# Overlapping-window attention with relative position terms, then an fp8 feed-forward

A Trainium2 kernel in raw Bass, and a series of changes to it. Each change is traced through the code, then its result is given.

The two images are cut into 64 strips, and for each strip the kernel runs a layer norm, projections, windowed softmax attention, an output projection with residual, and a feed-forward in four chunks of 512 tokens. Strip 0 is prepared ahead of a hardware loop; each trip then finishes strip `i` while it prepares strip `i + 1`. The tensor engine writes the eight PSUM banks, the scalar engine makes fp16 high parts and exponentials, the vector engine makes low parts, maxima and sums, the gpsimd engine shares the subtractions, and the sync engine moves data. Most hand-overs are semaphores whose awaited count is computed by `nth(strip, per_strip, k)`. The output buffer `y_sb` has two slots, each with its own `f_stored` semaphore.

## The inputs

The reference program's inputs, by name, type and shape:

~~~text
x: float32 [2, 96, 256, 256]
L0_conv_qkv_w: float32 [288, 96]
L0_conv_qkv_b: float32 [288]
L0_conv_proj_w: float32 [96, 96]
L0_conv_proj_b: float32 [96]
L0_conv_rel_height: float32 [23, 16]
L0_conv_rel_width: float32 [23, 16]
L0_ffn_W1: float32 [384, 96]
L0_ffn_b1: float32 [384]
L0_ffn_W2: float32 [96, 384]
L0_ffn_b2: float32 [96]
~~~

## The kernel

This version passes the check below.

~~~python
from contextlib import ExitStack
import concourse.bass as bass
from concourse import mybir
F32, F16, BF16, F8 = mybir.dt.float32, mybir.dt.float16, mybir.dt.bfloat16, mybir.dt.float8e5
ALU, ACT, AX = mybir.AluOpType, mybir.ActivationFunctionType, mybir.AxisListType
C = 96
H, DH = 6, 16
WS, PAD, OWS = 8, 2, 12
IMG, BATCH = 256, 2
NW = IMG // WS
STRIPS = BATCH * IMG // WS
TOK = NW * WS * WS
KW = IMG + 8
KT = OWS * KW
WIN = OWS * WS
N = 512
HID = 384
MC = HID // 128
SCALE = DH ** -0.5
R_LH, R_LW, R_MASK, R_MAX, R_ALL = 48, 72, 104, 106, 108
VG = 66
LN1_N = [min(N, KT - c * N) for c in range(-(-KT // N))]
NL = len(LN1_N)
NQ = TOK // N
NP = NQ + NL + 2 * NQ
PAIRS = NW // 2
VC = NW // 4 + PAIRS // 4
def metaformer(nc, x_strips, x_valid, wq_rows, w_qkv, rel_w, rel_h, w_proj, b_proj, w1t, b1, w2t, b2,
               k_const, q_const, ident_d, center_d, mean_d, y_strips):
    ctx = ExitStack()
    with ctx:
        def sb(name, shape, dt):
            return ctx.enter_context(nc.sbuf_tensor(name, shape, dt))
        def sem(name):
            return ctx.enter_context(nc.semaphore(name))
        q_stack = sb("q_stack", [128, H, TOK], F16)
        k_stack = sb("k_stack", [128, H, KT], F16)
        x_in = sb("x_in", [C, KT], F32)
        x_res = sb("x_res", [C, TOK], F32)
        x_hi = sb("x_hi", [C + 1, KT], F16)
        x_lo = sb("x_lo", [C + 1, KT], F16)
        arena = sb("arena", [128, 4 * TOK // 2 * 2 - TOK + KT], F32)
        a16 = arena[:, :].bitcast(F16)
        q_hi, q_lo = a16[:, 0:TOK], a16[:, TOK:2 * TOK]
        lh_hi, lh_lo = a16[:, 2 * TOK:3 * TOK], a16[:, 3 * TOK:4 * TOK]
        lw_hi, lw_lo = a16[:, 4 * TOK:5 * TOK], a16[:, 5 * TOK:6 * TOK]
        k_hi, k_lo = a16[:, 6 * TOK:6 * TOK + KT], a16[:, 6 * TOK + KT:6 * TOK + 2 * KT]
        PN = 3 * H * 64
        p32 = [arena[:, s * PN:(s + 1) * PN] for s in range(2)]
        p_lo = [arena[:, 2 * PN + s * PN // 2:2 * PN + (s + 1) * PN // 2].bitcast(F16) for s in range(2)]
        oT = arena[:, 3 * PN:3 * PN + TOK].rearrange("p (j t) -> p j t", t=128)
        v_main = sb("v_main", [128, NW, 3, VG], F16)
        v_left = sb("v_left", [128, PAIRS, 3, VG], F16)
        o_sum = sb("o_sum", [128, 2, 6, DH], F32)
        r_den = sb("r_den", [128, 2, 6], F32)
        o_sb = sb("o_sb", [128, NW, 64], F32)
        mx = sb("mx", [128, H, PAIRS], F32)
        nm_hi = sb("nm_hi", [C, 128], F16)
        nm_lo = sb("nm_lo", [C, 128], F16)
        sq = sb("sq", [C, 2, N], F32)
        lnv = sb("lnv", [C, N], F32)
        rstd = sb("rstd", [C, 2, N], F32)
        xn = sb("xn", [C, 2, N], F32)
        t8 = sb("t8", [C, 2, N], F8)
        h16 = sb("h16", [128, MC, N], F16)
        r16 = sb("r16", [128, MC, N], F16)
        h8 = sb("h8", [128, 2, MC, N], F8)
        y16 = sb("y16", [C, N], F16)
        z16 = sb("z16", [C, N], F16)
        y_sb = sb("y_sb", [C, 2, N], F32)
        wq_r = sb("wq_r", [C, C + 1], F32)
        wqkv = sb("wqkv", [C + 1, 3 * C], F32)
        wqkv_hi = sb("wqkv_hi", [C + 1, 3, C], F16)
        wqkv_lo = sb("wqkv_lo", [C + 1, 3, C], F16)
        wlw_hi = sb("wlw_hi", [C + 1, 2 * WS, C], F16)
        wlw_lo = sb("wlw_lo", [C + 1, 2 * WS, C], F16)
        wlh_hi = sb("wlh_hi", [C + 1, WS, H * OWS], F16)
        wlh_lo = sb("wlh_lo", [C + 1, WS, H * OWS], F16)
        wp = sb("wp", [128, 2, C], F32)
        bp = sb("bp", [C, 1], F32)
        w1q = sb("w1q", [C, HID], F8)
        w2q = sb("w2q", [128, MC, C], F8)
        b8 = sb("b8", [128, MC + 1], F8)
        bq = sb("bq", [128, MC + 1], F32)
        ident = sb("ident", [128, 128], F32)
        center = sb("center", [C, C], F32)
        mean = sb("mean", [C, C], F32)
        eps = sb("eps", [C, 2], F32)
        st_w1, st_w2 = arena[0:C, 0:HID], arena[:, HID:HID + MC * C]
        st_b = arena[:, 1024:1024 + MC + 1]
        st_rw = arena[0:C, 2048:2048 + 2 * WS * C]
        st_rh = arena[0:C, 4096:4096 + WS * H * OWS]
        ps = ctx.enter_context(nc.psum_tensor("ps", [128, 8, N], F32))
        w_loaded, w_zero, w_scaled, w_folded, w_hi, w_ready = map(
            sem, ("w_loaded", "w_zero", "w_scaled", "w_folded", "w_hi", "w_ready"))
        x_loaded, valid_loaded, xres_copied = map(sem, ("x_loaded", "valid_loaded", "xres_copied"))
        ln_xc, ln_sq, ln_var, ln_log, ln_rstd, ln_xn, ln_hi, ln_lo = map(
            sem, ("ln_xc", "ln_sq", "ln_var", "ln_log", "ln_rstd", "ln_xn", "ln_hi", "ln_lo"))
        pj_psum, pj_hi, pj_lo = map(sem, ("pj_psum", "pj_hi", "pj_lo"))
        q_stacked, k_stacked, lh_stacked, lw_stacked, nm_stacked = map(
            sem, ("q_stacked", "k_stacked", "lh_stacked", "lw_stacked", "nm_stacked"))
        s_psum, exp_done, plo_pool, plo_dve, pv_psum, pv_sum, pv_out = map(
            sem, ("s_psum", "exp_done", "plo_pool", "plo_dve", "pv_psum", "pv_sum", "pv_out"))
        oT_psum, oT_done, op_psum, res_done = map(sem, ("oT_psum", "oT_done", "op_psum", "res_done"))
        f_xc, f_sq, f_var, f_log, f_rstd, f_t8, f_h, f_h16, f_r16, f_h8, f_y, f_y16, f_z16, f_out = map(
            sem, ("f_xc", "f_sq", "f_var", "f_log", "f_rstd", "f_t8", "f_h", "f_h16", "f_r16", "f_h8", "f_y",
                  "f_y16", "f_z16", "f_out"))
        f_stored = sem("f_stored_even"), sem("f_stored_odd")
        v_psum, v_hi, v_lo = map(sem, ("v_psum", "v_hi", "v_lo"))
        mx_psum, mx_done, mT_psum, nm_hi_done, nm_lo_done = map(
            sem, ("mx_psum", "mx_done", "mT_psum", "nm_hi_done", "nm_lo_done"))
        block = ctx.enter_context(nc.Block())
        def nth(strip, per_strip, k):
            return strip * per_strip + k
        def queries(t):
            return t.rearrange("p (b r c) -> p b r c", r=OWS, c=2)[:, 1:1 + NW * WS // 2, PAD:PAD + WS, :]
        xh_q, xl_q = queries(x_hi[:, :]), queries(x_lo[:, :])
        res_out = x_res[:, :].rearrange("c (g k w t) -> c g w k t", g=2, w=2, t=64)
        N_LOADS = 15
        def own_wait(engine):
            engine.wait_ge(w_loaded, 16 * N_LOADS)
        STACK = dict(q=3 * H, k=3 * H, lh=2 * H, lw=2 * H)
        @block.sync
        def _(sp):
            for dst, src in ((wq_r[:, :], wq_rows), (wqkv[:, :], w_qkv), (st_rw, rel_w), (st_rh, rel_h),
                             (wp[0:48, :, :], w_proj), (wp[64:112, :, :], w_proj), (bp[:, :], b_proj),
                             (st_w1, w1t), (st_w2, w2t), (st_b[:, 0:MC], b1), (st_b[0:C, MC:MC + 1], b2),
                             (ident[:, :], ident_d), (center[:, :], center_d), (mean[:, :], mean_d),
                             (x_hi[C:C + 1, :], x_valid[0, :, :])):
                sp.dma_start(dst, src).then_inc(w_loaded, 16)
            sp.dma_start(x_in[:, :], x_strips[0, :, :]).then_inc(x_loaded, 16)
            for h in range(H):
                sp.dma_start(k_stack[R_LH:R_ALL, h, :], k_const).then_inc(k_stacked, 16)
                sp.dma_start(q_stack[R_MASK:R_MAX, h, :], q_const).then_inc(q_stacked, 16)
            def stack_parts(a):
                for name, done, chunk0, chunks, width, lands in (
                        ("q", q_stacked, 0, NQ, DH, ((q_hi, q_stack, 0), (q_lo, q_stack, 16), (q_hi, q_stack, 32))),
                        ("k", k_stacked, NQ, NL, DH, ((k_hi, k_stack, 0), (k_hi, k_stack, 16), (k_lo, k_stack, 32))),
                        ("lh", lh_stacked, NQ + NL, NQ, OWS, ((lh_hi, q_stack, R_LH), (lh_lo, q_stack, R_LH + OWS))),
                        ("lw", lw_stacked, 2 * NQ + NL, NQ, DH, ((lw_hi, q_stack, R_LW), (lw_lo, q_stack, R_LW + DH)))):
                    sp.wait_ge(pj_lo, nth(a, NP, chunk0 + chunks))
                    for part, stack, row in lands:
                        for h in range(H):
                            sp.dma_start(stack[row:row + width, h, :], part[width * h:width * (h + 1), :])\
                              .then_inc(done, 16)
            def store(i):
                for f in range(NQ):
                    sp.wait_ge(f_out, nth(i, NQ, f + 1))
                    sp.dma_start(y_strips[i, :, f * N:(f + 1) * N], y_sb[:, f % 2, :]).then_inc(f_stored[f % 2], 16)
            def load_next(a):
                sp.wait_ge(xres_copied, nth(a, 1, 1))
                sp.dma_start(x_in[:, :], x_strips[a + 1, :, :]).then_inc(x_loaded, 16)
                sp.wait_ge(v_psum, nth(a, VC, VC))
                sp.dma_start(x_hi[C:C + 1, :], x_valid[a + 1, :, :]).then_inc(valid_loaded, 16)
            def stack_max(a):
                sp.wait_ge(nm_lo_done, nth(a, 1, 1))
                for row, part in ((R_MAX, nm_hi), (R_MAX + 1, nm_lo)):
                    sp.dma_start(q_stack[row:row + 1, :, :].rearrange("o h (j t) -> o (h j) t", t=128), part[:, :])\
                      .then_inc(nm_stacked, 16)
            stack_parts(0)
            load_next(0)
            stack_max(0)
            with sp.Fori(0, STRIPS - 2) as i:
                stack_parts(i + 1)
                store(i)
                load_next(i + 1)
                stack_max(i + 1)
            stack_parts(STRIPS - 1)
            store(STRIPS - 2)
            stack_max(STRIPS - 1)
            store(STRIPS - 1)
            for stored in f_stored:
                sp.wait_ge(stored, 16 * (1 + NQ // 2 * STRIPS))
        @block.tensor
        def _(pe):
            mm = nc.tensor.matmul
            def three(out, w_h, w_l, x_h, x_l, data_stationary=False):
                pairs = ((w_h, x_h), (w_l, x_h), (w_h, x_l))
                for n, (w, x) in enumerate(pairs):
                    a, b = (x, w) if data_stationary else (w, x)
                    last = mm(out, a, b, start=n == 0, stop=n == 2)
                return last
            def setup():
                pe.wait_ge(w_loaded, 16 * N_LOADS)
                pe.wait_ge(w_scaled, 2)
                for c in range(2 * WS):
                    mm(ps[0:C + 1, c // 4, C * (c % 4):C * (c % 4 + 1)], wq_r[:, :], st_rw[:, c * C:(c + 1) * C],
                       start=True, stop=True)
                for c in range(WS):
                    w = H * OWS
                    last = mm(ps[0:C + 1, 4 + c // 4, w * (c % 4):w * (c % 4 + 1)], wq_r[:, :],
                              st_rh[:, c * w:(c + 1) * w], start=True, stop=True)
                last.then_inc(w_folded, 1)
                pe.wait_ge(w_ready, 1)
            def ln1(a, first=False):
                pe.wait_ge(x_loaded, 16 * nth(a, 1, 1))
                if not first:
                    pe.wait_ge(nm_lo_done, nth(a, 1, 0))
                for t in range(NL + 1):
                    if t < NL:
                        n = LN1_N[t]
                        if t >= 3:
                            pe.wait_ge(ln_xn, nth(a, NL, t - 2))
                        mm(ps[0:C, t % 3, 0:n], center[:, :], x_in[:, t * N:t * N + n], start=True, stop=True)\
                            .then_inc(ln_xc, 1)
                    if t >= 1:
                        c = t - 1
                        n = LN1_N[c]
                        pe.wait_ge(ln_sq, nth(a, NL, c + 1))
                        mm(ps[0:C, 3 + c % 3, 0:n], mean[:, :], sq[:, c % 2, 0:n], start=True, stop=True)\
                            .then_inc(ln_var, 1)
            def proj(a, first=False):
                pe.wait_ge(ln_hi, nth(a, NL, NL))
                pe.wait_ge(ln_lo, nth(a, NL, NL))
                if first:
                    pe.wait_ge(ln_xn, NL)
                else:
                    pe.wait_ge(valid_loaded, 16 * nth(a, 1, 0))
                    pe.wait_ge(res_done, nth(a - 1, 4, 4))
                for c in range(NP):
                    if c >= 8:
                        pe.wait_ge(pj_lo, nth(a, NP, c - 7))
                    b = c % 8
                    if c < NQ:
                        pairs = slice(32 * c, 32 * c + 32)
                        last = three(ps[0:C, b, :], wqkv_hi[:, 0, :], wqkv_lo[:, 0, :], xh_q[:, pairs], xl_q[:, pairs])
                    elif c < NQ + NL:
                        o = (c - NQ) * N
                        n = LN1_N[c - NQ]
                        last = three(ps[0:C, b, 0:n], wqkv_hi[:, 1, :], wqkv_lo[:, 1, :],
                                     x_hi[:, o:o + n], x_lo[:, o:o + n])
                    elif c < 2 * NQ + NL:
                        for k in range(2):
                            r = 2 * (c - NQ - NL) + k
                            last = three(ps[0:H * OWS, b, 256 * k:256 * k + 256], wlh_hi[:, r, :], wlh_lo[:, r, :],
                                         xh_q[:, :, r, :], xl_q[:, :, r, :])
                    else:
                        par, yc = divmod(c - 2 * NQ - NL, 2)
                        for k in range(4):
                            cl = WS * par + 2 * k + yc
                            x_h, x_l = (t[:, 4 * par + k:NW * 4:8, :, yc] for t in (xh_q, xl_q))
                            last = three(ps[0:C, b, 128 * k:128 * k + 128], wlw_hi[:, cl, :], wlw_lo[:, cl, :],
                                         x_h, x_l)
                    last.then_inc(pj_psum, 1)
            def val(a, first=False):
                if first:
                    pe.wait_ge(pj_lo, NP)
                else:
                    pe.wait_ge(f_y16, nth(a - 1, NQ, NQ))
                for c in range(VC):
                    if c >= 8:
                        pe.wait_ge(v_lo, nth(a, VC, c - 7))
                    for k in range(4):
                        out = ps[:, c % 8, C * k:C * k + C]
                        if c < NW // 4:
                            w = 4 * c + k
                            tiles = (out, 0, 128, w),
                        else:
                            w = 8 * (c - NW // 4) + 2 * k
                            tiles = (out[0:64, :], 128, 192, w), (out[64:128, :], 128, 192, w + 1)
                        for o, t0, t1, w in tiles:
                            keys = slice(WIN * w + t0, WIN * w + t1)
                            last = three(o, wqkv_hi[:, 2, :], wqkv_lo[:, 2, :], x_hi[:, keys], x_lo[:, keys],
                                         data_stationary=True)
                    last.then_inc(v_psum, 1)
            def maxima(a):
                pe.wait_ge(v_lo, nth(a, VC, VC))
                pe.wait_ge(q_stacked, 16 * (H + nth(a, STACK["q"], STACK["q"])))
                pe.wait_ge(k_stacked, 16 * (H + nth(a, STACK["k"], STACK["k"])))
                pe.wait_ge(lh_stacked, 16 * nth(a, STACK["lh"], STACK["lh"]))
                pe.wait_ge(lw_stacked, 16 * nth(a, STACK["lw"], STACK["lw"]))
                for j in range(PAIRS):
                    if j >= 4:
                        pe.wait_ge(mx_done, nth(a, PAIRS, j - 3))
                    for h in range(H):
                        for e in range(2):
                            w = 2 * j + e
                            last = mm(ps[64 * e:64 * e + 64, 2 * (j % 4) + h // 3, 144 * (h % 3):144 * (h % 3) + 144],
                                      q_stack[0:R_MAX, h, 64 * w:64 * w + 64],
                                      k_stack[0:R_MAX, h, WIN * w:WIN * w + OWS * OWS], start=True, stop=True)
                    last.then_inc(mx_psum, 1)
                pe.wait_ge(mx_done, nth(a, PAIRS, PAIRS))
                nc.tensor.transpose(ps[0:C, 0, 0:128], mx[:, :, :].rearrange("p h j -> p (h j)"), ident[:, :])\
                    .then_inc(mT_psum, 1)
            def scores(i, j):
                if j >= 2:
                    pe.wait_ge(exp_done, nth(i, PAIRS, j - 1))
                b = 3 * (j % 2)
                for e in range(2):
                    w = 2 * j + e
                    for h in range(H):
                        q = q_stack[0:R_ALL, h, 64 * w:64 * w + 64]
                        mm(ps[:, b + e, 64 * h:64 * h + 64], k_stack[0:R_ALL, h, WIN * w:WIN * w + 128], q,
                           start=True, stop=True)
                for h in range(H):
                    for e in range(2):
                        w = 2 * j + e
                        last = mm(ps[64 * e:64 * e + 64, b + 2, 64 * h:64 * h + 64],
                                  k_stack[0:R_ALL, h, WIN * w + 128:WIN * w + 192],
                                  q_stack[0:R_ALL, h, 64 * w:64 * w + 64], start=True, stop=True)
                last.then_inc(s_psum, 1)
            def values(i, j):
                pe.wait_ge(plo_pool, nth(i, PAIRS, j + 1))
                pe.wait_ge(plo_dve, nth(i, PAIRS, j + 1))
                if j >= 1:
                    pe.wait_ge(pv_sum, nth(i, PAIRS, j))
                hi = p32[j % 2].bitcast(BF16).rearrange("p (b n t) -> p b n t", b=3, t=2)[:, :, :, 1]
                lo = p_lo[j % 2].rearrange("p (b n) -> p b n", b=3)
                for e in range(2):
                    rows = slice(64 * e, 64 * e + 64)
                    for g in range(3):
                        out = ps[:, 6 + e, VG * g:VG * g + VG - 1]
                        heads = slice(128 * g, 128 * g + 128)
                        vm = v_main[:, 2 * j + e, g, 0:VG - 1]
                        vl = v_left[rows, j, g, 0:VG - 1]
                        mm(out, hi[:, e, heads], vm, start=True, stop=False)
                        mm(out, lo[:, e, heads], vm, start=False, stop=False)
                        mm(out, hi[rows, 2, heads], vl, start=False, stop=False)
                        last = mm(out, lo[rows, 2, heads], vl, start=False, stop=True)
                last.then_inc(pv_psum, 1)
            def attn(i):
                pe.wait_ge(nm_stacked, 32 * nth(i, 1, 1))
                for t in range(PAIRS + 1):
                    if t < PAIRS:
                        scores(i, t)
                    if t >= 1:
                        values(i, t - 1)
            def outp(i):
                for j in range(PAIRS):
                    pe.wait_ge(pv_out, nth(i, PAIRS, PAIRS))
                    last = nc.tensor.transpose(ps[:, j // 4, 128 * (j % 4):128 * (j % 4) + 128],
                                               o_sb[:, 2 * j:2 * j + 2, :].rearrange("p w c -> p (w c)"), ident[:, :])
                    if j % 4 == 3:
                        last.then_inc(oT_psum, 1)
                for g in range(2):
                    pe.wait_ge(oT_done, nth(i, 4, 2 * g + 2))
                    for e in range(2):
                        rows = slice(64 * e, 64 * e + 48)
                        for ab in range(2):
                            last = mm(ps[0:C, 4 + 2 * g + e, :], wp[rows, ab, :],
                                      oT[rows, 8 * g:8 * g + 8, 64 * ab:64 * ab + 64], start=ab == 0, stop=ab == 1)
                        last.then_inc(op_psum, 1)
            def ffn(i, first_wait):
                first_wait()
                for t in range(NQ + 3):
                    if t < NQ:
                        f = t
                        pe.wait_ge(res_done, nth(i, 4, 2 * (f // 2) + 2))
                        if f >= 2:
                            pe.wait_ge(f_t8, nth(i, NQ, f - 1))
                        mm(ps[0:C, f % 2, :], center[:, :], x_res[:, f * N:(f + 1) * N], start=True, stop=True)\
                            .then_inc(f_xc, 1)
                    if 0 <= t - 1 < NQ:
                        f = t - 1
                        pe.wait_ge(f_sq, nth(i, NQ, f + 1))
                        if f >= 1:
                            pe.wait_ge(f_log, nth(i, NQ, f))
                        mm(ps[0:C, 2, :], mean[:, :], sq[:, f % 2, :], start=True, stop=True).then_inc(f_var, 1)
                    if 0 <= t - 2 < NQ:
                        f = t - 2
                        own_wait(pe)
                        pe.wait_ge(f_t8, nth(i, NQ, f + 1))
                        if f >= 1:
                            pe.wait_ge(f_h16, nth(i, NQ, f))
                        for m in range(MC):
                            last = mm(ps[:, 3 + m, :], w1q[:, 128 * m:128 * m + 128], t8[:, f % 2, :],
                                      start=True, stop=True)
                        last.then_inc(f_h, 1)
                    if 0 <= t - 3 < NQ:
                        f = t - 3
                        own_wait(pe)
                        pe.wait_ge(f_h8, nth(i, NQ, f + 1))
                        if f >= 2:
                            pe.wait_ge(f_y16, nth(i, NQ, f - 1))
                        for m in range(MC):
                            last = mm(ps[0:C, 6 + f % 2, :], w2q[:, m, :], h8[:, f % 2, m, :],
                                      start=m == 0, stop=m == MC - 1)
                        last.then_inc(f_y, 1)
            setup()
            ln1(0, first=True)
            proj(0, first=True)
            val(0, first=True)
            maxima(0)
            with pe.Fori(0, STRIPS - 1) as i:
                ln1(i + 1)
                pe.wait_ge(ln_xn, nth(i + 1, NL, NL))
                attn(i)
                outp(i)
                proj(i + 1)
                ffn(i, lambda: pe.wait_ge(pj_lo, nth(i + 1, NP, NP)))
                val(i + 1)
                maxima(i + 1)
            pe.wait_ge(nm_lo_done, STRIPS)
            attn(STRIPS - 1)
            outp(STRIPS - 1)
            ffn(STRIPS - 1, lambda: pe.wait_ge(res_done, 4 * STRIPS))
        def proj_views(c):
            b = c % 8
            if c < NQ:
                s = slice(c * N, c * N + N)
                return ps[0:C, b, :], q_hi[0:C, s], q_lo[0:C, s]
            if c < NQ + NL:
                o, n = (c - NQ) * N, LN1_N[c - NQ]
                return ps[0:C, b, 0:n], k_hi[0:C, o:o + n], k_lo[0:C, o:o + n]
            if c < 2 * NQ + NL:
                r = 2 * (c - NQ - NL)
                rows = slice(0, H * OWS)
                return (ps[rows, b, :].rearrange("p (x b y) -> p x b y", x=2, y=2),
                        *(t[rows, :].rearrange("p (b x y) -> p x b y", x=WS, y=2)[:, r:r + 2]
                          for t in (lh_hi, lh_lo)))
            par, yc = divmod(c - 2 * NQ - NL, 2)
            return (ps[0:C, b, :].rearrange("p (k m x) -> p k m x", k=4, x=WS),
                    *(t[0:C, :].rearrange("p (m e k x y) -> p e y k m x", e=2, k=4, x=WS, y=2)[:, par, yc]
                      for t in (lw_hi, lw_lo)))
        def val_views(c):
            src = ps[:, c % 8, 0:4 * C].rearrange("p (g a d) -> p g a d", a=2, d=DH)
            if c < NW // 4:
                v = v_main[:, 4 * c:4 * c + 4, :, :]
            else:
                k = c - NW // 4
                v = v_left[:, 4 * k:4 * k + 4, :, :]
            v = v.rearrange("p w g n -> p (w g) n")
            hi, lo = (v[:, :, o:o + 48].rearrange("p g (a d) -> p g a d", d=DH)[:, :, 0:3:2, :] for o in (0, 16))
            return src, hi, lo
        def fold_views(c):
            if c < 4:
                s = slice(4 * c, 4 * c + 4)
                return (ps[0:C + 1, c, 0:4 * C].rearrange("p (k n) -> p k n", k=4), wlw_hi[:, s, :], wlw_lo[:, s, :])
            s = slice(4 * (c - 4), 4 * (c - 4) + 4)
            return (ps[0:C + 1, c, 0:4 * H * OWS].rearrange("p (k n) -> p k n", k=4), wlh_hi[:, s, :], wlh_lo[:, s, :])
        @block.scalar
        def _(act):
            copy = nc.scalar.copy
            activation = nc.scalar.activation
            def setup():
                nc.scalar.preload_act_table_set("natural_log_exp_and_others")
                act.wait_ge(w_loaded, 16 * N_LOADS)
                act.wait_ge(w_zero, 1)
                nc.scalar.mul(wq_r[:, :], wq_r[:, :], SCALE).then_inc(w_scaled, 1)
                nc.scalar.mul(wqkv[:, 0:C], wqkv[:, 0:C], SCALE).then_inc(w_scaled, 1)
                act.wait_ge(w_scaled, 2)
                copy(wqkv_hi[:, :, :].rearrange("p a n -> p (a n)"), wqkv[:, :]).then_inc(w_hi, 1)
                copy(w1q[:, :], st_w1, saturate=False).then_inc(w_hi, 1)
                copy(w2q[:, :, :].rearrange("p m n -> p (m n)"), st_w2, saturate=False).then_inc(w_hi, 1)
                copy(b8[:, 0:MC], st_b[:, 0:MC], saturate=False)
                copy(b8[0:C, MC:MC + 1], st_b[0:C, MC:MC + 1], saturate=False).then_inc(w_hi, 1)
                act.wait_ge(w_hi, 4)
                copy(bq[:, 0:MC], b8[:, 0:MC])
                copy(bq[0:C, MC:MC + 1], b8[0:C, MC:MC + 1]).then_inc(w_hi, 1)
                act.wait_ge(w_folded, 1)
                for c in range(6):
                    src, hi, _ = fold_views(c)
                    copy(hi, src).then_inc(w_hi, 1)
            def ln_rstd_of(var, n, e, slot, logged, made, v_log):
                activation(lnv[:, 0:n], var, ACT.Ln, bias=eps[:, e:e + 1]).then_inc(logged, 1)
                act.wait_ge(logged, v_log)
                activation(rstd[:, slot, 0:n], lnv[:, 0:n], ACT.Exp, scale=-0.5).then_inc(made, 1)
            def ln1(a):
                for t in range(NL + 2):
                    if t < NL:
                        n = LN1_N[t]
                        act.wait_ge(ln_xc, nth(a, NL, t + 1))
                        if t >= 2:
                            act.wait_ge(ln_var, nth(a, NL, t - 1))
                        activation(sq[:, t % 2, 0:n], ps[0:C, t % 3, 0:n], ACT.Square).then_inc(ln_sq, 1)
                    if 0 <= t - 1 < NL:
                        c = t - 1
                        n = LN1_N[c]
                        act.wait_ge(ln_var, nth(a, NL, c + 1))
                        if c >= 1:
                            act.wait_ge(ln_rstd, nth(a, NL, c))
                        if c >= 2:
                            act.wait_ge(ln_xn, nth(a, NL, c - 1))
                        ln_rstd_of(ps[0:C, 3 + c % 3, 0:n], n, 0, c % 2, ln_log, ln_rstd, nth(a, NL, c + 1))
                    if t >= 2:
                        c = t - 2
                        n = LN1_N[c]
                        act.wait_ge(ln_xn, nth(a, NL, c + 1))
                        copy(x_hi[0:C, c * N:c * N + n], xn[:, c % 2, 0:n]).then_inc(ln_hi, 1)
            def proj(a):
                for c in range(NP):
                    act.wait_ge(pj_psum, nth(a, NP, c + 1))
                    src, hi, _ = proj_views(c)
                    copy(hi, src).then_inc(pj_hi, 1)
            def val(a):
                for c in range(VC):
                    act.wait_ge(v_psum, nth(a, VC, c + 1))
                    src, hi, _ = val_views(c)
                    copy(hi, src).then_inc(v_hi, 1)
            def maxima(a, first=False):
                act.wait_ge(mT_psum, nth(a, 1, 1))
                if not first:
                    act.wait_ge(nm_stacked, 32 * nth(a, 1, 0))
                nc.scalar.mul(nm_hi[:, :], ps[0:C, 0, 0:128], -1.0).then_inc(nm_hi_done, 1)
            def attn(i):
                for j in range(PAIRS):
                    act.wait_ge(s_psum, nth(i, PAIRS, j + 1))
                    if j >= 2:
                        act.wait_ge(pv_psum, nth(i, PAIRS, j - 1))
                        act.wait_ge(plo_pool, nth(i, PAIRS, j - 1))
                        act.wait_ge(plo_dve, nth(i, PAIRS, j - 1))
                    b = 3 * (j % 2)
                    activation(p32[j % 2].rearrange("p (b n) -> p b n", b=3), ps[:, b:b + 3, 0:H * 64], ACT.Exp)\
                        .then_inc(exp_done, 1)
            def outp(i):
                for k in range(4):
                    act.wait_ge(oT_psum, nth(i, 4, k + 1))
                    copy(oT[:, 4 * k:4 * k + 4, :], ps[:, k, :].rearrange("p (j t) -> p j t", t=128))\
                        .then_inc(oT_done, 1)
            def ffn(i):
                for t in range(NQ + 3):
                    if t < NQ:
                        f = t
                        act.wait_ge(f_xc, nth(i, NQ, f + 1))
                        if f >= 2:
                            act.wait_ge(f_var, nth(i, NQ, f - 1))
                        activation(sq[:, f % 2, :], ps[0:C, f % 2, :], ACT.Square).then_inc(f_sq, 1)
                    if 0 <= t - 1 < NQ:
                        f = t - 1
                        act.wait_ge(f_var, nth(i, NQ, f + 1))
                        if f >= 1:
                            act.wait_ge(f_rstd, nth(i, NQ, f))
                        if f >= 2:
                            act.wait_ge(f_t8, nth(i, NQ, f - 1))
                        ln_rstd_of(ps[0:C, 2, :], N, 1, f % 2, f_log, f_rstd, nth(i, NQ, f + 1))
                    if 0 <= t - 2 < NQ:
                        f = t - 2
                        act.wait_ge(f_h, nth(i, NQ, f + 1))
                        if f >= 1:
                            act.wait_ge(f_r16, nth(i, NQ, f))
                        copy(h16[:, :, :], ps[:, 3:3 + MC, :]).then_inc(f_h16, 1)
                    if 0 <= t - 3 < NQ:
                        f = t - 3
                        act.wait_ge(f_y, nth(i, NQ, f + 1))
                        if f >= 1:
                            act.wait_ge(f_z16, nth(i, NQ, f))
                        copy(y16[:, :], ps[0:C, 6 + f % 2, :]).then_inc(f_y16, 1)
            def residual(a, first=False):
                if first:
                    act.wait_ge(x_loaded, 16)
                else:
                    act.wait_ge(f_out, nth(a - 1, NQ, NQ))
                dst = x_res[:, :].rearrange("p (b x y) -> p b x y", x=WS, y=2)
                copy(dst, queries(x_in[:, :])).then_inc(xres_copied, 1)
            setup()
            ln1(0)
            residual(0, first=True)
            proj(0)
            val(0)
            maxima(0, first=True)
            with act.Fori(0, STRIPS - 1) as i:
                ln1(i + 1)
                attn(i)
                outp(i)
                proj(i + 1)
                ffn(i)
                residual(i + 1)
                val(i + 1)
                maxima(i + 1)
            attn(STRIPS - 1)
            outp(STRIPS - 1)
            ffn(STRIPS - 1)
        @block.vector
        def _(dve):
            tt = nc.vector.tensor_tensor
            def setup():
                nc.vector.memset(eps[:, 0:1], 1e-6)
                nc.vector.memset(eps[:, 1:2], 1e-5).then_inc(w_zero, 1)
                nc.vector.memset(o_sb[:, :, :], 0.0)
                for n, stored in enumerate(f_stored):
                    nc.vector.memset(y_sb[:, n, :], 0.0).then_inc(stored, 16)
                nc.vector.memset(x_lo[C:C + 1, :], 0.0)
                nc.vector.memset(v_main[:, :, :, VG - 2:VG], 1.0)
                nc.vector.memset(v_left[:, :, :, VG - 2:VG], 1.0)
                dve.wait_ge(w_hi, 5)
                tt(wqkv_lo[:, :, :].rearrange("p a n -> p (a n)"), wqkv[:, :],
                   wqkv_hi[:, :, :].rearrange("p a n -> p (a n)"), ALU.subtract)
                for c in range(6):
                    dve.wait_ge(w_hi, 6 + c)
                    src, hi, lo = fold_views(c)
                    last = tt(lo, src, hi, ALU.subtract)
                last.then_inc(w_ready, 1)
            def ln1(a):
                for c in range(NL):
                    n = LN1_N[c]
                    dve.wait_ge(ln_rstd, nth(a, NL, c + 1))
                    if c >= 2:
                        dve.wait_ge(ln_hi, nth(a, NL, c - 1))
                        dve.wait_ge(ln_lo, nth(a, NL, c - 1))
                    tt(xn[:, c % 2, 0:n], ps[0:C, c % 3, 0:n], rstd[:, c % 2, 0:n], ALU.mult).then_inc(ln_xn, 1)
            def proj(a):
                for c in range(NP):
                    dve.wait_ge(pj_hi, nth(a, NP, c + 1))
                    src, hi, lo = proj_views(c)
                    tt(lo, src, hi, ALU.subtract).then_inc(pj_lo, 1)
            def val(a):
                for c in range(VC):
                    dve.wait_ge(v_hi, nth(a, VC, c + 1))
                    src, hi, lo = val_views(c)
                    tt(lo, src, hi, ALU.subtract).then_inc(v_lo, 1)
            def maxima(a):
                for j in range(PAIRS):
                    dve.wait_ge(mx_psum, nth(a, PAIRS, j + 1))
                    b = 2 * (j % 4)
                    nc.vector.tensor_reduce(
                        mx[:, :, j].rearrange("p (b h) -> p b h", b=2),
                        ps[:, b:b + 2, 0:432].rearrange("p b (h k) -> p b h k", h=3),
                        axis=AX.X, op=ALU.max).then_inc(mx_done, 1)
                dve.wait_ge(nm_hi_done, nth(a, 1, 1))
                nc.vector.scalar_tensor_tensor(out=nm_lo[:, :], in0=ps[0:C, 0, 0:128], scalar=-1.0, in1=nm_hi[:, :],
                                               op0=ALU.mult, op1=ALU.subtract).then_inc(nm_lo_done, 1)
            def p_low(i, j):
                dve.wait_ge(exp_done, nth(i, PAIRS, j + 1))
                if j >= 2:
                    dve.wait_ge(pv_psum, nth(i, PAIRS, j - 1))
                n = 2 * H * 64
                hi = p32[j % 2].bitcast(BF16).rearrange("p (n t) -> p n t", t=2)[:, :, 1]
                tt(p_lo[j % 2][:, 0:n], p32[j % 2][:, 0:n], hi[:, 0:n], ALU.subtract).then_inc(plo_dve, 1)
            def heads_out(i, j):
                dve.wait_ge(pv_psum, nth(i, PAIRS, j + 1))
                s = j % 2
                src = ps[:, 6:8, 0:3 * VG].rearrange("p w (g n) -> p w g n", n=VG)
                for ab in range(2):
                    rows = slice(64 * ab, 64 * ab + 64)
                    for e in range(2):
                        nc.vector.tensor_reduce(
                            o_sum[rows, s, 3 * e:3 * e + 3, :],
                            src[rows, e, :, 32 * ab:32 * ab + 32].rearrange("p g (v d) -> p g d v", v=2),
                            axis=AX.X, op=ALU.add)
                nc.vector.reciprocal(r_den[:, s, :].rearrange("p (w g) -> p w g", w=2), src[:, :, :, VG - 2]).then_inc(pv_sum, 1)
                dve.wait_ge(pv_sum, nth(i, PAIRS, j + 1))
                tt(o_sb[:, 2 * j:2 * j + 2, 0:48].rearrange("p w (g d) -> p w g d", d=DH),
                   o_sum[:, s, :, :].rearrange("p (w g) d -> p w g d", w=2),
                   r_den[:, s, :].rearrange("p (w g o) -> p w g o", w=2, o=1).to_broadcast([128, 2, 3, DH]),
                   ALU.mult).then_inc(pv_out, 1)
            def attn(i):
                for t in range(PAIRS + 1):
                    if t < PAIRS:
                        p_low(i, t)
                    if t >= 1:
                        heads_out(i, t - 1)
            def outp(i):
                for c in range(4):
                    dve.wait_ge(op_psum, nth(i, 4, c + 1))
                    dve.wait_ge(xres_copied, nth(i, 1, 1))
                    g, e = c // 2, c % 2
                    nc.vector.scalar_tensor_tensor(
                        out=res_out[:, g, e], in0=ps[0:C, 4 + c, :].rearrange("p (k t) -> p k t", t=64),
                        scalar=bp[:, 0:1], in1=res_out[:, g, e], op0=ALU.add, op1=ALU.add).then_inc(res_done, 1)
            def ffn(i):
                for t in range(NQ + 2):
                    if t < NQ:
                        f = t
                        own_wait(dve)
                        dve.wait_ge(f_rstd, nth(i, NQ, f + 1))
                        if f >= 2:
                            dve.wait_ge(f_h, nth(i, NQ, f - 1))
                        tt(t8[:, f % 2, :], ps[0:C, f % 2, :], rstd[:, f % 2, :], ALU.mult,
                           saturate=False).then_inc(f_t8, 1)
                    if 0 <= t - 1 < NQ:
                        f = t - 1
                        dve.wait_ge(f_h16, nth(i, NQ, f + 1))
                        if f >= 1:
                            dve.wait_ge(f_h8, nth(i, NQ, f))
                        for m in range(MC):
                            last = nc.vector.tensor_scalar(r16[:, m, :], h16[:, m, :], bq[:, m:m + 1], 0.0,
                                                           ALU.add, ALU.max)
                        last.then_inc(f_r16, 1)
                        own_wait(dve)
                        dve.wait_ge(f_r16, nth(i, NQ, f + 1))
                        if f >= 2:
                            dve.wait_ge(f_y, nth(i, NQ, f - 1))
                        nc.vector.tensor_copy(h8[:, f % 2, :, :], r16[:, :, :], saturate=False).then_inc(f_h8, 1)
                    if 0 <= t - 2 < NQ:
                        f = t - 2
                        out_of(i, f)
            def out_of(i, f):
                dve.wait_ge(f_y16, nth(i, NQ, f + 1))
                if f >= 1:
                    dve.wait_ge(f_out, nth(i, NQ, f))
                nc.vector.tensor_scalar(z16[:, :], y16[:, :], bq[0:C, MC:MC + 1], None, ALU.add).then_inc(f_z16, 1)
                dve.wait_ge(f_z16, nth(i, NQ, f + 1))
                dve.wait_ge(f_stored[f % 2], 16 * nth(i, NQ // 2, f // 2 + 1))
                tt(y_sb[:, f % 2, :], z16[:, :], x_res[:, f * N:(f + 1) * N], ALU.add).then_inc(f_out, 1)
            setup()
            ln1(0)
            proj(0)
            val(0)
            maxima(0)
            with dve.Fori(0, STRIPS - 1) as i:
                ln1(i + 1)
                attn(i)
                outp(i)
                proj(i + 1)
                ffn(i)
                val(i + 1)
                maxima(i + 1)
            attn(STRIPS - 1)
            outp(STRIPS - 1)
            ffn(STRIPS - 1)
        @block.gpsimd
        def _(pool):
            tt = nc.gpsimd.tensor_tensor
            def ln1(a):
                for c in range(NL):
                    n = LN1_N[c]
                    pool.wait_ge(ln_hi, nth(a, NL, c + 1))
                    tt(x_lo[0:C, c * N:c * N + n], xn[:, c % 2, 0:n], x_hi[0:C, c * N:c * N + n],
                       ALU.subtract).then_inc(ln_lo, 1)
            def attn(i):
                for j in range(PAIRS):
                    pool.wait_ge(exp_done, nth(i, PAIRS, j + 1))
                    if j >= 2:
                        pool.wait_ge(pv_psum, nth(i, PAIRS, j - 1))
                    n = 2 * H * 64
                    hi = p32[j % 2].bitcast(BF16).rearrange("p (n t) -> p n t", t=2)[:, :, 1]
                    tt(p_lo[j % 2][:, n:PN], p32[j % 2][:, n:PN], hi[:, n:PN], ALU.subtract).then_inc(plo_pool, 1)
            ln1(0)
            with pool.Fori(0, STRIPS - 1) as i:
                ln1(i + 1)
                attn(i)
            attn(STRIPS - 1)
def _layout(inp):
    import numpy as np
    f32, f16 = np.float32, np.float16
    x = np.asarray(inp["x"])
    pad = np.zeros((BATCH, C, IMG + 2 * PAD, KW), x.dtype)
    pad[:, :, PAD:PAD + IMG, PAD:PAD + IMG] = x
    inside = np.zeros((IMG + 2 * PAD, KW), f16)
    inside[PAD:PAD + IMG, PAD:PAD + IMG] = 1
    xs = np.empty((BATCH, IMG // WS, C, OWS, KW), x.dtype)
    valid = np.empty((BATCH, IMG // WS, OWS, KW), f16)
    for s in range(IMG // WS):
        xs[:, s] = pad[:, :, WS * s:WS * s + OWS, :]
        valid[:, s] = inside[WS * s:WS * s + OWS, :]
    qkv_w, qkv_b = np.asarray(inp["L0_conv_qkv_w"]), np.asarray(inp["L0_conv_qkv_b"])
    wq_rows = np.concatenate([qkv_w[0:C], qkv_b[0:C, None]], axis=1)
    w_qkv = np.concatenate([qkv_w.T, qkv_b[None, :]], axis=0)
    rw, rh = np.asarray(inp["L0_conv_rel_width"]), np.asarray(inp["L0_conv_rel_height"])
    rel_w = np.zeros((H, DH, 2 * WS, H, 16), rw.dtype)
    rel_h = np.zeros((H, DH, WS, H, OWS), rh.dtype)
    for h in range(H):
        for par in range(2):
            for y in range(WS):
                for r in range(OWS):
                    rel_w[h, :, WS * par + y, h, (r + WS * par) % 16] = rw[OWS - 1 + r - y]
        for xq in range(WS):
            for r in range(OWS):
                rel_h[h, :, xq, h, r] = rh[OWS - 1 + r - xq]
    proj_w = np.asarray(inp["L0_conv_proj_w"])
    w_proj = proj_w.T.reshape(3, 2, DH, C).transpose(0, 2, 1, 3).reshape(3 * DH, 2, C)
    w2 = np.asarray(inp["L0_ffn_W2"])
    rows, cols = np.arange(OWS)[:, None], np.arange(KW)[None, :]
    kc = np.zeros((R_ALL - R_LH, OWS, KW), f16)
    for r in range(OWS):
        kc[r] = kc[OWS + r] = (rows == r) & (cols >= 0)
    for r in range(16):
        kc[R_LW - R_LH + r] = kc[R_LW - R_LH + 16 + r] = (cols % 16 == r) & (rows >= 0)
    kc[R_MASK - R_LH] = np.where((cols % 16 >= 12) & (rows >= 0), -60000, 0)
    kc[R_MASK - R_LH + 1] = np.where((cols % 16 >= 4) & (cols % 16 < 8) & (rows >= 0), -60000, 0)
    kc[R_MAX - R_LH:] = 1
    qc = np.zeros((2, NW, 64), f16)
    qc[0, 0::2] = 60000
    qc[1, 1::2] = 60000
    return {
        "x_strips": _paired(xs).reshape(BATCH * IMG // WS, C, KT),
        "x_valid": _paired(valid).reshape(BATCH * IMG // WS, 1, KT),
        "wq_rows": wq_rows,
        "w_qkv": w_qkv,
        "rel_w": rel_w.reshape(C, 2 * WS * C),
        "rel_h": rel_h.reshape(C, WS * H * OWS),
        "w_proj": w_proj,
        "b_proj": np.asarray(inp["L0_conv_proj_b"]).reshape(C, 1),
        "w1t": np.asarray(inp["L0_ffn_W1"]).T,
        "b1": np.asarray(inp["L0_ffn_b1"]).reshape(MC, 128).T,
        "w2t": w2.T.reshape(MC, 128, C).transpose(1, 0, 2).reshape(128, MC * C),
        "b2": np.asarray(inp["L0_ffn_b2"]).reshape(C, 1),
        "k_const": _paired(kc),
        "q_const": qc.reshape(2, TOK),
        "ident": np.eye(128, dtype=f32),
        "center": (np.eye(C) - 1.0 / C).astype(f32),
        "mean": np.full((C, C), 1.0 / C, f32),
    }
def _paired(t):
    import numpy as np
    t = t.reshape(*t.shape[:-1], KW // 2, 2)
    return np.swapaxes(t, -3, -2).reshape(*t.shape[:-3], KT)
def kernel(**inputs):
    import numpy as np
    import concourse.bacc as bacc
    from concourse.bass_utils import run_bass_kernel_spmd
    nc = bacc.Bacc("TRN2", target_bir_lowering=False, num_devices=1)
    arrays = {k: np.ascontiguousarray(v) for k, v in _layout(inputs).items()}
    args = [nc.dram_tensor("in_" + k, v.shape, mybir.dt.from_np(v.dtype), kind="ExternalInput").ap()
            for k, v in arrays.items()]
    out = nc.dram_tensor("y_strips", (STRIPS, C, TOK), F32, kind="ExternalOutput").ap()
    metaformer(nc, *args, out)
    res = run_bass_kernel_spmd(nc, [{"in_" + k: v for k, v in arrays.items()}], core_ids=[0])
    y = np.asarray(res.results[0]["y_strips"]).reshape(BATCH, IMG // WS, C, IMG // 2, WS, 2)
    return np.ascontiguousarray(y.transpose(0, 2, 1, 4, 3, 5)).reshape(BATCH, C, IMG, IMG)
~~~

## The check

Each version is built for the chip and then run in the instruction-level simulator with its race detector on. The run must end, and the outputs must be finite and agree with the reference within bounds. A version can fail by a data race (a PSUM bank conflict among them), a semaphore race, a deadlock, NaN or inf, wrong values, a read of memory that it has not written, or a refusal by the build. The simulator fills memory that was never written with NaN and refuses most reads of bytes that still belong to an earlier tile.

## Change 1, to the kernel above

~~~diff
--- before.py
+++ after.py
@@ -148,6 +148,7 @@
                     sp.wait_ge(f_out, nth(i, NQ, f + 1))
                     sp.dma_start(y_strips[i, :, f * N:(f + 1) * N], y_sb[:, f % 2, :]).then_inc(f_stored[f % 2], 16)
             def load_next(a):
+                sp.wait_ge(ln_xc, nth(a, NL, NL))
                 sp.wait_ge(xres_copied, nth(a, 1, 1))
                 sp.dma_start(x_in[:, :], x_strips[a + 1, :, :]).then_inc(x_loaded, 16)
                 sp.wait_ge(v_psum, nth(a, VC, VC))
@@ -170,7 +171,7 @@
             stack_max(STRIPS - 1)
             store(STRIPS - 1)
             for stored in f_stored:
-                sp.wait_ge(stored, 16 * (1 + NQ // 2 * STRIPS))
+                sp.wait_ge(stored, 16 * NQ // 2 * STRIPS)
         @block.tensor
         def _(pe):
             mm = nc.tensor.matmul
@@ -567,8 +568,6 @@
                 nc.vector.memset(eps[:, 0:1], 1e-6)
                 nc.vector.memset(eps[:, 1:2], 1e-5).then_inc(w_zero, 1)
                 nc.vector.memset(o_sb[:, :, :], 0.0)
-                for n, stored in enumerate(f_stored):
-                    nc.vector.memset(y_sb[:, n, :], 0.0).then_inc(stored, 16)
                 nc.vector.memset(x_lo[C:C + 1, :], 0.0)
                 nc.vector.memset(v_main[:, :, :, VG - 2:VG], 1.0)
                 nc.vector.memset(v_left[:, :, :, VG - 2:VG], 1.0)
@@ -680,7 +679,7 @@
                     dve.wait_ge(f_out, nth(i, NQ, f))
                 nc.vector.tensor_scalar(z16[:, :], y16[:, :], bq[0:C, MC:MC + 1], None, ALU.add).then_inc(f_z16, 1)
                 dve.wait_ge(f_z16, nth(i, NQ, f + 1))
-                dve.wait_ge(f_stored[f % 2], 16 * nth(i, NQ // 2, f // 2 + 1))
+                dve.wait_ge(f_stored[f % 2], 16 * nth(i, NQ // 2, f // 2))
                 tt(y_sb[:, f % 2, :], z16[:, :], x_res[:, f * N:(f + 1) * N], ALU.add).then_inc(f_out, 1)
             setup()
             ln1(0)
~~~

The change adds a wait on `ln_xc` to `load_next`, removes the `memset` calls that filled `y_sb` and incremented `f_stored`, and lowers the two `f_stored` thresholds to match. Two things are to be checked: whether `ln_xc` reaches `nth(a, NL, NL)` without depending on the load it holds back, and whether each `f_stored` threshold in `out_of` covers the last store that read that `y_sb` slot.

`load_next(a)` overwrites `x_in` with strip a + 1. `ln_xc` gains 1 per `center` matmul in the tensor engine's `ln1`, NL = 7 per strip, so 7a + 7 means that all seven matmul reads of strip a are done; the copy in `residual`, the other reader, is covered by `xres_copied`. `ln1(a)` waits for `x_loaded` at 16 * (a + 1), which the first load and `load_next(0)` to `load_next(a - 1)` supply. The load of strip a + 1 feeds none of this. The sync engine also reaches the line after `stack_parts(a)`, whose `pj_lo` counts follow `ln1(a)`.

Each `y_sb` slot is stored twice per strip, 16 each time. Ahead of chunk f of strip i its slot has had 2i + f // 2 stores, and the wait is 16 times that: 0 at first use, 16 for chunk 2 of strip 0. The next store of the slot needs the `f_out` that this `tt` raises, so no later transfer can fill the count. The Trainium skill, "DMA: Bandwidth & Descriptors", says that the full 16 means all data landed. The `tt` writes the whole slot before `store` reads it. The closing wait is 16 * 4 // 2 * 64 = 2048, which is 128 stores of 16.

Verdict: it passes the check.

Result: the version passed the check.

## Change 2, to the kernel above

~~~diff
--- before.py
+++ after.py
@@ -567,8 +567,6 @@
                 nc.vector.memset(eps[:, 0:1], 1e-6)
                 nc.vector.memset(eps[:, 1:2], 1e-5).then_inc(w_zero, 1)
                 nc.vector.memset(o_sb[:, :, :], 0.0)
-                for n, stored in enumerate(f_stored):
-                    nc.vector.memset(y_sb[:, n, :], 0.0).then_inc(stored, 16)
                 nc.vector.memset(x_lo[C:C + 1, :], 0.0)
                 nc.vector.memset(v_main[:, :, :, VG - 2:VG], 1.0)
                 nc.vector.memset(v_left[:, :, :, VG - 2:VG], 1.0)
~~~

The change removes from the vector engine's `setup` the loop that zeroes both halves of `y_sb` and adds 16 to each `f_stored` semaphore. Two things are to be checked: whether every `y_sb` element is written before `store` reads it, and whether the stores issued before each `out_of` wait can raise `f_stored` to `16 * nth(i, NQ // 2, f // 2 + 1)`.

In `out_of`, `tt(y_sb[:, f % 2, :], z16[:, :], ...)` writes all 96 x 512 elements of a slot and increments `f_out`. `store` waits for `f_out` at 4i + f + 1 before its DMA reads that slot. Every stored element is therefore written first, and the zeros are not needed as data.

With the loop gone, `f_stored` rises by the DMA in `store`, 16 per transfer, from 0. Ahead of chunk 0 of strip 0 the vector engine waits for 16 * nth(0, 2, 0 + 1) = 16 on the even semaphore. The sync engine gets through `stack_parts(1)`, since the vector engine's `proj(i + 1)` stands ahead of `ffn(i)`, and enters `store(0)`. There `sp.wait_ge(f_out, nth(i, NQ, f + 1))` asks for 1.

`f_out` stands at 0, and its first increment belongs to the `tt` behind the vector engine's wait. The store needs that `tt`, and the `tt` needs 16 from that store. Chunk 1 asks the same of the odd semaphore but comes later in the vector engine's program. Neither engine moves again, so the run cannot end.

Verdict: it deadlocks.

Result: the version deadlocked.

~~~text
DeadlockException: Deadlock detected!
simulate(): machine quiescent with 7 timeline(s) still parked — deadlock:
  Core 0: DVE waits for SP, SP waits for DVE.
  The program has branches, so an instruction said to be still to come may never run.
  Core 0: DVE is stuck at I-4781 (TensorTensor, kernel.py:682): f_stored_even (Sem150) is 0 and must be >= 16. SP I-241 (DMACopy, kernel.py:149) would add 16, but comes 1 instruction after I-5403, where SP is stuck; 5 more instructions would add to it.
  Core 0: SP is stuck at I-5403 (FusedRegOps, just before kernel.py:149): f_out (Sem149) is 0 and must be >= 1. DVE I-4781 (TensorTensor, kernel.py:682) would add 1, but DVE is stuck at it; 7 more instructions would add to it.
[cut]
~~~

## Change 3, on top of change 1

~~~diff
--- before.py
+++ after.py
@@ -434,7 +434,6 @@
             copy = nc.scalar.copy
             activation = nc.scalar.activation
             def setup():
-                nc.scalar.preload_act_table_set("natural_log_exp_and_others")
                 act.wait_ge(w_loaded, 16 * N_LOADS)
                 act.wait_ge(w_zero, 1)
                 nc.scalar.mul(wq_r[:, :], wq_r[:, :], SCALE).then_inc(w_scaled, 1)
@@ -650,10 +649,10 @@
                 for t in range(NQ + 2):
                     if t < NQ:
                         f = t
-                        own_wait(dve)
                         dve.wait_ge(f_rstd, nth(i, NQ, f + 1))
                         if f >= 2:
                             dve.wait_ge(f_h, nth(i, NQ, f - 1))
+                        own_wait(dve)
                         tt(t8[:, f % 2, :], ps[0:C, f % 2, :], rstd[:, f % 2, :], ALU.mult,
                            saturate=False).then_inc(f_t8, 1)
                     if 0 <= t - 1 < NQ:
@@ -665,7 +664,6 @@
                             last = nc.vector.tensor_scalar(r16[:, m, :], h16[:, m, :], bq[:, m:m + 1], 0.0,
                                                            ALU.add, ALU.max)
                         last.then_inc(f_r16, 1)
-                        own_wait(dve)
                         dve.wait_ge(f_r16, nth(i, NQ, f + 1))
                         if f >= 2:
                             dve.wait_ge(f_y, nth(i, NQ, f - 1))
~~~

The change removes the `preload_act_table_set` call, moves `own_wait(dve)` after the other waits before the `t8` write, and drops it before the `h8` copy. Two things are to be checked: whether every scalar-engine function runs with a table set that contains it, and whether the remaining waits order the `h8` copy after the `r16` writes and the earlier reads of its slot.

The scalar engine runs copies, multiplications, `ACT.Square`, `ACT.Ln` and `ACT.Exp`. The deleted call names a table set; it takes no tile and increments no semaphore. The Trainium skill, "ScalarE: Activation LUTs", states that a compiler back-end pass puts a table load before every activation that needs one, and that `natural_log_exp_and_others` holds both exp and ln. Each function therefore still finds its table.

`r16` is written by three `tensor_scalar` calls, and the last one raises `f_r16`. The vector queue is strict FIFO, so the count 4i + f + 1 awaited before the `h8` copy covers all three. The readers of an `h8` slot are the `w2q` matmuls, which raise `f_y`. For f = 2 and 3 the wait at 4i + f - 1 covers chunk f - 2. For f = 0 and 1 of a later strip, `out_of(i - 1, 3)` has already waited for `f_y16` at 4i, and the scalar engine reaches that only after `f_y` at 4i.

`own_wait(dve)` asks for `w_loaded` at 240. The vector `setup` waits for `w_hi` at 5, which follows the scalar engine's own wait for 240, so moving or dropping it orders nothing new.

Verdict: it passes the check.

Result: the version passed the check.

## Change 4, to the kernel above

~~~diff
--- before.py
+++ after.py
@@ -358,7 +358,6 @@
                         mm(ps[0:C, 2, :], mean[:, :], sq[:, f % 2, :], start=True, stop=True).then_inc(f_var, 1)
                     if 0 <= t - 2 < NQ:
                         f = t - 2
-                        own_wait(pe)
                         pe.wait_ge(f_t8, nth(i, NQ, f + 1))
                         if f >= 1:
                             pe.wait_ge(f_h16, nth(i, NQ, f))
@@ -368,7 +367,6 @@
                         last.then_inc(f_h, 1)
                     if 0 <= t - 3 < NQ:
                         f = t - 3
-                        own_wait(pe)
                         pe.wait_ge(f_h8, nth(i, NQ, f + 1))
                         if f >= 2:
                             pe.wait_ge(f_y16, nth(i, NQ, f - 1))
~~~

The change removes both `own_wait(pe)` calls from the tensor engine's `ffn`, leaving the other waits before the two groups of matmuls. Two things are to be checked: whether the tensor engine's earlier waits order the writes of `w1q` and `w2q` before those matmuls, and whether `f_t8` and `f_h8` still order the writes of `t8` and `h8` before their reads.

`w1q` and `w2q` are written by scalar-engine copies in `setup`, each adding 1 to `w_hi`. That semaphore gets five increments there and six more from the `fold_views` copies, 11 in all. The vector engine's last `setup` subtraction waits for `w_hi` at 6 + 5 = 11, so all eleven writers have completed when it raises `w_ready`. The tensor engine's `setup` ends with `pe.wait_ge(w_ready, 1)`, ahead of every `ffn`. This chain orders both weight writes before the matmuls; `w_loaded` counts the fifteen setup DMAs, those into the staging area among them, and is awaited at the start of the same `setup`.

`t8[:, f % 2, :]` is written by a vector `tt` that raises `f_t8` once per chunk, and the `w1q` matmuls wait for 4i + f + 1, which includes chunk f. The `h8` copy raises `f_h8` likewise, and the `w2q` matmuls wait for 4i + f + 1. Overwriting is held from the other side: two chunks later in a strip the vector engine waits for `f_h` before `t8` and for `f_y` before `h8`, and for the first two chunks of a later strip `out_of(i - 1, 3)` has already waited for `f_y16` at 4i, which follows both. The bank waits on `f_h16` and `f_y16` also stand. Each read keeps its writer in front of it.

Verdict: it passes the check.

Result: the version passed the check.

## Change 5, to the kernel above

~~~diff
--- before.py
+++ after.py
@@ -148,6 +148,7 @@
                     sp.wait_ge(f_out, nth(i, NQ, f + 1))
                     sp.dma_start(y_strips[i, :, f * N:(f + 1) * N], y_sb[:, f % 2, :]).then_inc(f_stored[f % 2], 16)
             def load_next(a):
+                sp.wait_ge(ln_xc, nth(a, NL, NL))
                 sp.wait_ge(xres_copied, nth(a, 1, 1))
                 sp.dma_start(x_in[:, :], x_strips[a + 1, :, :]).then_inc(x_loaded, 16)
                 sp.wait_ge(v_psum, nth(a, VC, VC))
@@ -567,8 +568,6 @@
                 nc.vector.memset(eps[:, 0:1], 1e-6)
                 nc.vector.memset(eps[:, 1:2], 1e-5).then_inc(w_zero, 1)
                 nc.vector.memset(o_sb[:, :, :], 0.0)
-                for n, stored in enumerate(f_stored):
-                    nc.vector.memset(y_sb[:, n, :], 0.0).then_inc(stored, 16)
                 nc.vector.memset(x_lo[C:C + 1, :], 0.0)
                 nc.vector.memset(v_main[:, :, :, VG - 2:VG], 1.0)
                 nc.vector.memset(v_left[:, :, :, VG - 2:VG], 1.0)
~~~

The change adds a wait on `ln_xc` to `load_next` and removes from the vector engine's `setup` the `memset` calls that filled `y_sb` and incremented `f_stored`. Two things are to be checked: whether `f_stored` can reach the counts awaited in `out_of` and at the end of the sync engine's program, and whether `ln_xc` reaches `nth(a, NL, NL)` without depending on the load it holds back.

Each `f_stored` semaphore now rises only by the stores: 16 per transfer, two transfers per strip and slot. At chunk 0 of strip 0, `out_of` waits for 16 * nth(0, 2, 0 + 1) = 16 on the even semaphore, which stands at 0. The transfer that would add 16 is the first in `store(0)`, and the sync engine must first see `f_out` at 1. That increment hangs on the `tt` into `y_sb`, directly behind the vector engine's wait. The `tt` waits for the store and the store waits for the `tt`.

The closing wait carries the same surplus: 16 * (1 + 2 * 64) = 2064 against 128 transfers of 16, which make 2048. It stands at the end of the sync program, so strip 0 blocks first.

`ln_xc` gains 7 per strip from the `center` matmuls of `ln1(a)`. Those need `x_loaded` at 16 * (a + 1), which comes from the first load and the calls up to `load_next(a - 1)`, so the new wait does not depend on the load that it holds back. `load_next(0)` passes at 7, and the run then stops in `store(0)`.

Verdict: it deadlocks.

Result: the version deadlocked.

~~~text
DeadlockException: Deadlock detected!
simulate(): machine quiescent with 7 timeline(s) still parked — deadlock:
  Core 0: DVE waits for SP, SP waits for DVE.
  The program has branches, so an instruction said to be still to come may never run.
  Core 0: DVE is stuck at I-4787 (TensorTensor, kernel.py:683): f_stored_even (Sem150) is 0 and must be >= 16. SP I-242 (DMACopy, kernel.py:149) would add 16, but comes 1 instruction after I-5409, where SP is stuck; 5 more instructions would add to it.
  Core 0: SP is stuck at I-5409 (FusedRegOps, just before kernel.py:149): f_out (Sem149) is 0 and must be >= 1. DVE I-4787 (TensorTensor, kernel.py:683) would add 1, but DVE is stuck at it; 7 more instructions would add to it.
[cut]
~~~
